# A change to a kernel

A Trainium2 kernel in Tile. Each change is traced through the code before it is run; then its result is given, and at the end why.

## The inputs

From the reference program:

~~~python
kernel_name = 'mk_sandwich_d1_jaxref_r8_a3af0e'
~~~

The reference program's inputs, by name, type and shape:

~~~text
L0_attn_x: float32 [1, 2048, 256]
L0_attn_Wq: float32 [256, 256]
L0_attn_Wk: float32 [256, 256]
L0_attn_Wv: float32 [256, 256]
L0_attn_Wo: float32 [256, 256]
L0_attn_conv_w: float32 [256, 1, 4]
L0_attn_conv_b: float32 [256]
L0_attn_Wig: float32 [256, 256]
L0_attn_big: float32 [256]
L0_attn_Wog: float32 [256, 256]
L0_attn_bog: float32 [256]
L0_attn_Wg: float32 [256, 16]
L0_attn_bg: float32 [16]
L0_attn_vnw: float32 [16]
L0_attn_vnb: float32 [16]
L0_attn_mnw: float32 [16]
L0_attn_mnb: float32 [16]
L0_attn_gnw: float32 [256]
L0_attn_gnb: float32 [256]
L0_attn_ln1w: float32 [256]
L0_attn_ln1b: float32 [256]
L0_attn_ln2w: float32 [256]
L0_attn_ln2b: float32 [256]
L0_attn_Wgate: float32 [256, 1024]
L0_attn_Wval: float32 [256, 1024]
L0_attn_Wout: float32 [1024, 256]
L0_ffn_router_w: float32 [8, 256]
L0_ffn_w_gate: float32 [8, 256, 176]
L0_ffn_w_up: float32 [8, 256, 176]
L0_ffn_w_down: float32 [8, 176, 256]
L0_ffn_sw_gate: float32 [256, 704]
L0_ffn_sw_up: float32 [256, 704]
L0_ffn_sw_down: float32 [704, 256]
L0_ffn_shared_gate_w: float32 [256]
~~~

## The kernel

This version passes the check below. Parts that the changes do not touch are left out, as marked.

~~~python
from contextlib import ExitStack
import concourse.bass as bass
import concourse.tile as tile
from concourse import mybir
from concourse.masks import make_identity, make_upper_triangular
from concourse._compat import with_exitstack
F32 = mybir.dt.float32
U32 = mybir.dt.uint32
I32 = mybir.dt.int32
AF = mybir.ActivationFunctionType
ALU = mybir.AluOpType
AX = mybir.AxisListType
SP, PE = mybir.EngineType.SP, mybir.EngineType.PE
P = 128
EPS = 1e-5
L2_EPS = 1e-12
TB = 256
TOPK = 2
@with_exitstack
def kernel_body(ctx: ExitStack, tc: tile.TileContext, a: dict, out: bass.AP):
    nc = tc.nc
    x = a["x"].rearrange("b t c -> (b t) c")
    y_out = out.rearrange("b t c -> (b t) c")
    T, C = x.shape
    H = a["Wg"].shape[1]
    D = C // H
    KC = C // P
    KCONV = a["conv_w"].shape[2]
    HALO = KCONV - 1
    FF = a["Wgate"].shape[1]
    NF = FF // P
    E, _, I = a["w_gate"].shape
    SI = a["sw_gate"].shape[1]
    GU = 2 * I
    WE = KC * GU + 2 * C
    NS = SI // P
    TAIL = SI - NS * P
    NT = TB // P
    NB = T // TB
    NH = NT * H
    NP = NT * TOPK
    assert T % TB == 0 and NT == 2 and KC == 2 and P < I <= 2 * P and TAIL == 64 and E == 8
    ES = T + P
    NR = T * TOPK // P + E - 1
    ROWS = E * ES + E * P
    const = ctx.enter_context(tc.tile_pool(name="const", bufs=1))
    wpool = ctx.enter_context(tc.tile_pool(name="weights", bufs=1))
    act = ctx.enter_context(tc.tile_pool(name="act", bufs=1))
    small = ctx.enter_context(tc.tile_pool(name="small", bufs=2))
    ps = ctx.enter_context(tc.tile_pool(name="ps", bufs=2, space=bass.MemoryType.PSUM))
    def psum(part):
        return ps.tile([P, 512], F32, tag=part, name=f"ps{part}")
    ident = const.tile([P, P], F32, name="ident")
    make_identity(nc, ident)
    ones = const.tile([P, P], F32, name="ones")
    nc.gpsimd.memset(ones, 1.0)
    earlier = const.tile([P, P], F32, name="earlier")
    make_upper_triangular(nc, earlier, diag=False)
    zeros = const.tile([P, C], F32, name="zeros")
    nc.gpsimd.memset(zeros, 0.0)
    count_i = const.tile([P, NR], I32, name="count_i")
    nc.gpsimd.iota(count_i, [[1, NR]], base=0, channel_multiplier=0)
    count = const.tile([P, NR], F32, name="count")
    nc.vector.tensor_copy(count, count_i)
    experts_iota = count[:, 0:E]
    first_rows = const.tile([P, E], F32, name="first_rows")
    nc.vector.tensor_scalar(first_rows, experts_iota, float(ES), None, ALU.mult)
    block_rows = const.tile([P, NR], F32, name="block_rows")
# ... lines 69 to 71 left out
    fs = tc.dram_tile([T, C], F32, name="fs")
    def in_tokens(ap, b):
        return ap[b * TB : (b + 1) * TB, :].rearrange("(n p) c -> p n c", p=P)
    x_tiles = {}
    def load_x(b):
        x_tiles[b] = act.tile([P, NT, C], F32, tag="x", name=f"x_{b}", bufs=NB)
        nc.sync.dma_start(x_tiles[b], in_tokens(x, b))
    load_x(0)
    names = ("ln1w", "ln1b", "ln2w", "ln2b", "conv_b", "gnw", "gnb", "big", "bog")
    setup = act.tile([P, NT, C], F32, tag="sqA", name="setup")
# ... lines 82 to 84 left out
    bg_raw = const.tile([1, H], F32, name="bg_raw")
    nc.sync.dma_start(bg_raw, a["bg"].unsqueeze(0))
    conv_w = const.tile([P, KC, KCONV], F32, name="conv_w")
    nc.sync.dma_start(conv_w, a["conv_w"].rearrange("(k p) o j -> p k (o j)", p=P))
    def in_rows(ap):
        return ap.rearrange("(k p) n -> p k n", p=P)
    w_qk = wpool.tile([P, KC, 2 * C], F32, name="w_qk")
    nc.sync.dma_start(w_qk[:, :, 0:C], in_rows(a["Wq"]))
    nc.sync.dma_start(w_qk[:, :, C:], in_rows(a["Wk"]))
    w_v = wpool.tile([P, KC, C], F32, name="w_v")
    nc.sync.dma_start(w_v, in_rows(a["Wv"]))
    load_x(1)
    w_io = wpool.tile([P, KC, 2 * C], F32, name="w_io")
    nc.sync.dma_start(w_io[:, :, 0:C], in_rows(a["Wig"]))
    nc.sync.dma_start(w_io[:, :, C:], in_rows(a["Wog"]))
    w_g_raw = const.tile([P, KC, H], F32, name="w_g_raw")
    nc.sync.dma_start(w_g_raw, in_rows(a["Wg"]))
    w_o = wpool.tile([P, KC, C], F32, name="w_o")
    nc.sync.dma_start(w_o, in_rows(a["Wo"]))
    head_rows = {}
    for nm in ("vnw", "vnb", "mnw", "mnb"):
        head_rows[nm] = const.tile([P, D], F32, name=nm)
# ... lines 107 to 110 left out
    w_gate = wpool.tile([P, KC, FF], F32, name="w_gate")
    nc.sync.dma_start(w_gate, in_rows(a["Wgate"]))
    w_val = wpool.tile([P, KC, FF], F32, name="w_val")
    nc.sync.dma_start(w_val, in_rows(a["Wval"]))
    w_out = wpool.tile([P, NF, C], F32, name="w_out")
# ... lines 116 to 118 left out
    s_gu = wpool.tile([P, KC, (2 * NS + 1) * P], F32, name="s_gu")
    for c0, c1, src in (
        (0, NS * P, a["sw_gate"][:, 0 : NS * P]),
        (NS * P, 2 * NS * P, a["sw_up"][:, 0 : NS * P]),
        (2 * NS * P, 2 * NS * P + TAIL, a["sw_up"][:, NS * P :]),
        (2 * NS * P + TAIL, (2 * NS + 1) * P, a["sw_gate"][:, NS * P :]),
    ):
        nc.sync.dma_start(s_gu[:, :, c0:c1], in_rows(src))
    s_down = wpool.tile([P, NS + 1, C], F32, name="s_down")
    nc.sync.dma_start(s_down[:, 0:NS, :], in_rows(a["sw_down"][0 : NS * P, :]))
    nc.sync.dma_start(s_down[0:TAIL, NS, :], a["sw_down"][NS * P :, :])
    m_w = wpool.tile([P, E * WE], F32, name="m_w")
# ... lines 131 to 143 left out
    bg_row = act.tile([P, NT, C], F32, tag="sqB", name="bg_row")[0:1, 0, :]
# ... lines 145 to 147 left out
    NV = len(names) + 1
    cols = const.tile([P, KC, NV], F32, name="cols")
    w_r = const.tile([P, KC, E + 1], F32, name="w_r")
    for src, dst, n in (
        (rows, cols[:, :, 0 : NV - 1], NV - 1), (bg_row, cols[:, :, NV - 1 :], 1), (r_rows, w_r, E + 1),
    ):
        pt = psum("S")
# ... lines 155 to 161 left out
    ln1w, ln1b, ln2w, ln2b, conv_b, gnw, gnb, big_h, bog_h, bg_h = (
        [cols[:, k, r : r + 1] for k in range(KC)] for r in range(NV)
    )
    w_g = wpool.tile([P, KC, C], F32, name="w_g")
# ... lines 166 to 169 left out
    wv_sum = const.tile([P, KC * H], F32, name="wv_sum")
# ... lines 171 to 173 left out
        wv_heads, wv_sum.unsqueeze(2).to_broadcast([P, KC * H, D]), -1.0 / D, wv_heads,
        ALU.mult, ALU.add,
    )
    def rsqrt(engine, part, y, t):
        w = small.tile(list(t.shape), F32, tag=f"rw{part}{t.shape[1]}", name="rw")
        engine.tensor_scalar(
            y.bitcast(I32), t.bitcast(I32), -0.5, float(0x5F3759DF), ALU.mult, ALU.add
        )
        for _ in range(3):
            engine.tensor_tensor(w, y, y, ALU.mult)
            if engine is nc.vector:
                engine.scalar_tensor_tensor(w, w, -0.5, t, ALU.mult, ALU.mult)
                engine.scalar_tensor_tensor(y, w, 1.5, y, ALU.add, ALU.mult)
            else:
                engine.tensor_tensor(w, w, t, ALU.mult)
                engine.tensor_scalar(w, w, -0.5, 1.5, ALU.mult, ALU.add)
                engine.tensor_tensor(y, y, w, ALU.mult)
    def stats(part, src):
        st = small.tile([P, NT, 6], F32, tag=f"st{part}", name="ln_st")
        mv = small.tile([P, NT, 2], F32, tag=f"mv{part}", name="ln_mv")
        for n in range(NT):
            nc.vector.bn_stats(st[:, n, :], src[:, n, :])
            nc.vector.bn_aggr(mv[:, n, :], st[:, n, :])
        return mv
    def normalize(dst, src, mv, rs):
        for n in range(NT):
            nc.vector.tensor_scalar(
                dst[:, n, :], src[:, n, :], mv[:, n, 0:1], rs[:, n : n + 1],
                ALU.subtract, ALU.mult,
            )
    def layernorm(part, dst, src, engine):
        mv = stats(part, src)
        va = small.tile([P, NT], F32, tag=f"va{part}", name="ln_va")
        rs = small.tile([P, NT], F32, tag=f"rs{part}", name="ln_rs")
        engine.tensor_scalar(va, mv[:, :, 1], EPS, None, ALU.add)
        rsqrt(engine, part, rs, va)
        normalize(dst, src, mv, rs)
    def heads(t):
        return t.rearrange("p n (h d) -> p (n h) d", d=D)
    def per_head(s):
        return s.unsqueeze(2).to_broadcast([P, NH, D])
    def over_heads(row):
        return row.unsqueeze(1).to_broadcast([P, NH, D])
    def center(dst, src):
        total = small.tile([P, NH], F32, tag="hn_sum", name="hn_sum")
        nc.vector.tensor_reduce(total, heads(src), AX.X, ALU.add)
        nc.vector.scalar_tensor_tensor(
            heads(dst), per_head(total), -1.0 / D, heads(src), ALU.mult, ALU.add
        )
    def sum_squares(part, dst, t):
        sq = act.tile([P, NT, C], F32, tag=f"sq{part}", name="sq")
        nc.scalar.activation(sq, t, AF.Square)
        nc.vector.tensor_reduce(dst, heads(sq), AX.X, ALU.add)
    def to_channels(part, src):
        pt = psum(part)
        for k in range(KC):
            for n in range(NT):
                nc.tensor.transpose(
                    pt[:, k * TB + n * P : k * TB + (n + 1) * P], src[:, n, k * P : (k + 1) * P],
                    ident,
                )
        return pt.rearrange("p (k t) -> p k t", k=KC)
    def product(po, lhs, rhs):
        for i in range(len(lhs)):
            nc.tensor.matmul(po, lhs[i], rhs[i], start=(i == 0), stop=(i == len(lhs) - 1))
    def tok(n):
        return slice(n * P, (n + 1) * P)
    live = [{} for _ in range(NB)]
    halo, last = [None], [None]
    def project(b):
        xt = x_tiles[b]
        mv = stats("A", xt)
        sc = small.tile([P, 2 * NT], F32, tag="sc", name=f"sc_{b}")
        va = small.tile([P, 2 * NT], F32, tag="va", name=f"va_{b}")
        nc.gpsimd.tensor_scalar(va[:, 0:NT], mv[:, :, 1], EPS, None, ALU.add)
        nc.gpsimd.tensor_scalar(va[:, NT:], mv[:, :, 1], 1.0 + EPS, EPS * EPS, ALU.mult, ALU.add)
        rsqrt(nc.gpsimd, "A", sc, va)
        inner = sc[:, NT:]
        ln = act.tile([P, NT, C], F32, tag="ln1", name=f"ln1_{b}", bufs=3)
        normalize(ln, xt, mv, inner)
        back = small.tile([P, NT], F32, tag="back", name=f"back_{b}", bufs=3)
        nc.gpsimd.tensor_tensor(back, va[:, NT:], inner, ALU.mult)
        nc.gpsimd.tensor_tensor(back, back, sc[:, 0:NT], ALU.mult)
        yield
        hT = act.tile([P, KC, HALO + TB], F32, tag="hT", name=f"hT_{b}", bufs=2)
        if halo[0] is None:
            nc.gpsimd.memset(hT[:, :, 0:HALO], 0.0)
        else:
            nc.gpsimd.tensor_copy(hT[:, :, 0:HALO], halo[0][:, :, TB : TB + HALO])
        pt = to_channels("A", ln)
        for k in range(KC):
            nc.scalar.activation(
# ... lines 266 to 269 left out
        xc = act.tile([P, KC, TB], F32, tag="xc", name=f"xc_{b}")
# ... lines 271 to 281 left out
        q = act.tile([P, NT, C], F32, tag="q", name=f"q_{b}", bufs=2)
        k_ = act.tile([P, NT, C], F32, tag="k", name=f"k_{b}")
        v = act.tile([P, NT, C], F32, tag="v", name=f"v_{b}")
        lhs = [[hT[:, k, HALO + n * P : HALO + (n + 1) * P] for k in range(KC)] for n in range(NT)]
        ss = small.tile([P, 3, NH], F32, tag="ss", name=f"ss_{b}")
        for j, (dst, w) in enumerate(
            ((q, w_qk[:, :, 0:C]), (k_, w_qk[:, :, C:]), (v, w_v))
        ):
            po = psum("A")
            for n in range(NT):
                product(po[:, n * C : (n + 1) * C], lhs[n], [w[:, k, :] for k in range(KC)])
            po = po.rearrange("p (n c) -> p n c", n=NT)
            nc.scalar.copy(dst, po)
            sum_squares("A", ss[:, j, :], dst)
            yield
        nc.vector.tensor_scalar(ss[:, 1, :], ss[:, 1, :], 4.0, 4.0 * L2_EPS, ALU.mult, ALU.add)
        nc.vector.tensor_scalar(ss[:, 2, :], ss[:, 2, :], 1.0 / D, EPS, ALU.mult, ALU.add)
        rkv = small.tile([P, 2 * NH], F32, tag="rkv", name=f"rkv_{b}")
        rsqrt(nc.vector, "A", rkv, ss[:, 1:3, :].rearrange("p j n -> p (j n)"))
        eq = small.tile([P, NH], F32, tag="eq", name=f"eq_{b}", bufs=3)
        nc.gpsimd.tensor_scalar(eq, ss[:, 0, :], D * EPS, D * EPS * L2_EPS, ALU.mult, ALU.add)
        yield
        nc.vector.tensor_tensor(heads(v), heads(v), per_head(rkv[:, NH:]), ALU.mult)
        nc.gpsimd.tensor_tensor(heads(v), heads(v), over_heads(head_rows["vnw"]), ALU.mult)
        nc.gpsimd.tensor_tensor(heads(v), heads(v), over_heads(head_rows["vnb"]), ALU.add)
        nc.vector.tensor_tensor(heads(k_), heads(k_), per_head(rkv[:, 0:NH]), ALU.mult)
        nc.vector.tensor_tensor(v, v, k_, ALU.mult)
        yield
        gates = []
        for j, (w, bias) in enumerate(((w_io, big_h), (w_io, bog_h), (w_g, bg_h))):
            t = act.tile([P, KC, TB], F32, tag=f"gate{j}", name=f"gate{j}_{b}", bufs=2)
            po = psum("A")
            for m in range(KC):
# ... lines 315 to 319 left out
                nc.scalar.activation(
                    t[:, m, :], po[:, m * TB : (m + 1) * TB], AF.Tanh, bias=bias[m], scale=0.5
                )
            gates.append(t)
            yield
        ti, to, gamma = gates
        nc.gpsimd.tensor_scalar(gamma, gamma, 0.5, 0.5, ALU.mult, ALU.add)
        pt = to_channels("A", v)
        nc.vector.scalar_tensor_tensor(ti, ti, 1.0, pt, ALU.add, ALU.mult)
        live[b].update(u=ti, to=to, gamma=gamma, q=q, eq=eq, ln=ln, back=back)
    def remember(b):
        t = live[b]
        mem = act.tile([P, KC, TB], F32, tag="mem", name=f"mem_{b}", bufs=2)
        for k in range(KC):
            nc.vector.tensor_tensor_scan(
                mem[:, k, :], t["gamma"][:, k, :], t["u"][:, k, :],
                0.0 if last[0] is None else last[0][:, k, TB - 1 : TB], ALU.mult, ALU.add,
            )
        last[0] = mem
        yield
        pt = psum("B")
        for n in range(NT):
            for k in range(KC):
                nc.tensor.transpose(
                    pt[:, n * C + k * P : n * C + (k + 1) * P], mem[:, k, tok(n)], ident
                )
        o = act.tile([P, NT, C], F32, tag="o", name=f"o_{b}")
        center(o, pt.rearrange("p (n c) -> p n c", n=NT))
        sm = small.tile([P, NH], F32, tag="sm", name=f"sm_{b}")
        rm = small.tile([P, NH], F32, tag="rm", name=f"rm_{b}")
        sum_squares("B", sm, o)
        nc.vector.tensor_scalar(sm, sm, 1.0 / D, EPS, ALU.mult, ALU.add)
        rsqrt(nc.vector, "B", rm, sm)
        yield
        nc.vector.tensor_tensor(heads(o), heads(o), per_head(rm), ALU.mult)
        nc.gpsimd.tensor_tensor(heads(o), heads(o), over_heads(head_rows["mnw"]), ALU.mult)
        nc.gpsimd.tensor_tensor(heads(o), heads(o), over_heads(head_rows["mnb"]), ALU.add)
        nc.vector.tensor_tensor(o, o, t["q"], ALU.mult)
        yield
        center(o, o)
        s2 = small.tile([P, NH], F32, tag="sm", name=f"s2_{b}")
        r2 = small.tile([P, NH], F32, tag="rm", name=f"r2_{b}")
        sum_squares("B", s2, o)
        nc.vector.tensor_tensor(s2, s2, t["eq"], ALU.add)
        rsqrt(nc.vector, "B", r2, s2)
        nc.vector.tensor_tensor(heads(o), heads(o), per_head(r2), ALU.mult)
        yield
        pt = to_channels("B", o)
        oT = act.tile([P, KC, TB], F32, tag="oT", name=f"oT_{b}")
        for k in range(KC):
            nc.scalar.activation(oT[:, k, :], pt[:, k, :], AF.Identity, bias=gnb[k], scale=gnw[k])
        nc.vector.scalar_tensor_tensor(oT, t["to"], 1.0, oT, ALU.add, ALU.mult)
        yield
        po = psum("B")
        h1 = act.tile([P, NT, C], F32, tag="h1", name=f"h1_{b}", bufs=2)
        for n in range(NT):
            pn = po[:, n * C : (n + 1) * C]
            product(pn, [oT[:, k, tok(n)] for k in range(KC)], [w_o[:, k, :] for k in range(KC)])
            nc.vector.scalar_tensor_tensor(
                h1[:, n, :], t["ln"][:, n, :], t["back"][:, n : n + 1], pn, ALU.mult, ALU.add
            )
        t["h1"] = h1
    def perceptron(b):
        t = live[b]
        y, h1 = x_tiles[b], t["h1"]
        ln = act.tile([P, NT, C], F32, tag="ln2", name=f"ln2_{b}")
        layernorm("M", ln, h1, nc.vector)
        yield
        h2T = act.tile([P, KC, TB], F32, tag="h2T", name=f"h2T_{b}")
        pt = to_channels("M", ln)
        for k in range(KC):
            nc.scalar.activation(
                h2T[:, k, :], pt[:, k, :], AF.Identity, bias=ln2b[k], scale=ln2w[k]
            )
        yield
        hid = act.tile([P, NF, TB], F32, tag="hid", name=f"hid_{b}")
        rhs = [h2T[:, k, :] for k in range(KC)]
        for f in range(NF):
            po = psum("M")
            product(po[:, 0:TB], [w_gate[:, k, tok(f)] for k in range(KC)], rhs)
            product(po[:, TB:], [w_val[:, k, tok(f)] for k in range(KC)], rhs)
            nc.scalar.activation(hid[:, f, :], po[:, 0:TB], AF.Silu)
            nc.vector.tensor_tensor(hid[:, f, :], hid[:, f, :], po[:, TB:], ALU.mult)
            yield
        po = psum("M")
        for n in range(NT):
            product(
                po[:, n * C : (n + 1) * C],
                [hid[:, f, tok(n)] for f in range(NF)], [w_out[:, f, :] for f in range(NF)],
            )
            yield
        nc.vector.tensor_tensor(h1, h1, po.rearrange("p (n c) -> p n c", n=NT), ALU.add)
        layernorm("M", h1, h1, nc.vector)
        nc.gpsimd.tensor_tensor(y, y, h1, ALU.add)
    scatters = []
    masks = const.tile([P, NB, NP, E], F32, name="masks")
    rows_f = const.tile([P, NB, NP], F32, name="rows_f")
    seen = const.tile([P, 2, E], F32, name="seen")
    nc.gpsimd.memset(seen, 0.0)
    def apart(inst, others):
        for other in others:
            tc.declare_no_dep(inst, other, reason="every pair and every padding has its own rows")
        others.append(inst)
    def after(inst, others):
        for other in others:
            tc.add_manual_dep(
                inst, other.name,
                mybir.DependencyInfo(mybir.DependencyClass.Sync, mybir.DependencyReason.DATA),
                reason="reads rows that it may have written",
            )
    def route(b):
        t = live[b]
        ln = act.tile([P, NT, C], F32, tag="ln3", name=f"ln3_{b}", bufs=2)
        layernorm("R", ln, x_tiles[b], nc.vector)
        yield
        yT = act.tile([P, KC, TB], F32, tag="yT", name=f"yT_{b}", bufs=4)
        nc.scalar.copy(yT, to_channels("M", ln))
        yield
        po = psum("M")
        for n in range(NT):
            product(
                po[:, n * 16 : n * 16 + E + 1],
                [yT[:, k, tok(n)] for k in range(KC)], [w_r[:, k, :] for k in range(KC)],
            )
        lg = small.tile([P, NT, E + 1], F32, tag="lg", name=f"lg_{b}")
# ... lines 445 to 448 left out
        top = small.tile([P, NT, E], F32, tag="top", name=f"top_{b}")
        idx = small.tile([P, NT, E], U32, tag="idx", name=f"idx_{b}")
# ... lines 451 to 453 left out
        idf = small.tile([P, NT, TOPK], F32, tag="idf", name=f"idf_{b}")
# ... lines 455 to 462 left out
        chosen = small.tile([P, NT, E], F32, tag="chosen", name=f"chosen_{b}")
# ... lines 464 to 470 left out
        rank = small.tile([P, NT, E], F32, tag="rank", name=f"rank_{b}")
# ... lines 472 to 475 left out
        at = small.tile([P, NT, TOPK, E], F32, tag="at", name=f"at_{b}")
# ... lines 477 to 484 left out
        rows = small.tile([P, NP], I32, tag="rows", name=f"rows_{b}")
# ... lines 486 to 494 left out
        th = small.tile([P, NT, 2], F32, tag="th", name=f"th_{b}")
        nc.vector.tensor_tensor(th[:, :, 0], top[:, :, 0], top[:, :, 1], ALU.subtract)
        nc.vector.tensor_copy(th[:, :, 1], lg[:, :, E])
        nc.scalar.activation(th, th, AF.Tanh, scale=0.5)
        wt = small.tile([P, NT, 3], F32, tag="wt", name=f"wt_{b}", bufs=NB)
        nc.gpsimd.tensor_scalar(wt[:, :, 0], th[:, :, 0], 0.5, 0.5, ALU.mult, ALU.add)
        nc.gpsimd.tensor_scalar(wt[:, :, 1], th[:, :, 0], -0.5, 0.5, ALU.mult, ALU.add)
        nc.gpsimd.tensor_scalar(wt[:, :, 2], th[:, :, 1], 0.5, 0.5, ALU.mult, ALU.add)
        t.update(yT=yT, wt=wt)
    def shared(b):
        t = live[b]
        rhs = [t["yT"][:, k, :] for k in range(KC)]
        hid = act.tile([P, NS + 1, TB], F32, tag="shid", name=f"shid_{b}")
        def chunk(c):
            return [s_gu[:, k, c * P : (c + 1) * P] for k in range(KC)]
        for f in range(NS + 1):
            po = psum("S")
            if f < NS:
                product(po[:, 0:TB], chunk(f), rhs)
                product(po[:, TB:], chunk(NS + f), rhs)
                nc.scalar.activation(hid[:, f, :], po[:, 0:TB], AF.Silu)
                nc.vector.tensor_tensor(hid[:, f, :], hid[:, f, :], po[:, TB:], ALU.mult)
            else:
                product(po[:, 0:TB], chunk(2 * NS), rhs)
                nc.scalar.activation(hid[0:TAIL, f, :], po[TAIL:, 0:TB], AF.Silu)
                nc.vector.tensor_tensor(
                    hid[0:TAIL, f, :], hid[0:TAIL, f, :], po[0:TAIL, 0:TB], ALU.mult
                )
            yield
        po = psum("S")
        f_ = act.tile([P, NT, C], F32, tag="f", name=f"f_{b}", bufs=2)
        for n in range(NT):
            pn = po[:, n * C : (n + 1) * C]
            product(
                pn, [hid[:, f, tok(n)] for f in range(NS)] + [hid[0:TAIL, NS, tok(n)]],
                [s_down[:, f, :] for f in range(NS)] + [s_down[0:TAIL, NS, :]],
            )
            nc.scalar.activation(f_[:, n, :], pn, AF.Copy, scale=t["wt"][:, n, 2:3])
            yield
        nc.sync.dma_start(in_tokens(fs, b), f_)
    for e in range(E):
        r0 = E * ES + e * P
        scatters.append(nc.sync.dma_start(xs[r0 : r0 + P, :], zeros).ins)
    def tables():
        pc = psum("M")
        nc.tensor.matmul(pc[:, 0:E], ones, seen[:, 0, :], start=True, stop=True)
        n_e = small.tile([P, E], F32, tag="n_e", name="n_e", bufs=1)
        nc.vector.tensor_copy(n_e, pc[:, 0:E])
        pad_i = small.tile([P, E], I32, tag="pad_i", name="pad_i", bufs=1)
        nc.vector.tensor_tensor(pad_i, n_e, first_rows, ALU.add)
        steps = T // P
        shape = [P, E, steps]
        full = act.tile(shape, F32, tag="gate0", name="full", bufs=2)
        nc.vector.tensor_tensor(
            full, n_e.unsqueeze(2).to_broadcast(shape),
            block_rows[:, 0:steps].unsqueeze(1).to_broadcast(shape), ALU.is_gt,
        )
        blocks = small.tile([P, E], F32, tag="blocks", name="blocks", bufs=1)
        nc.vector.tensor_reduce(blocks, full, AX.X, ALU.add)
        ends = small.tile([P, E], F32, tag="ends", name="ends", bufs=1)
        nc.vector.tensor_tensor_scan(ends, ones[:, 0:E], blocks, 0.0, ALU.mult, ALU.add)
        shape = [P, NR, E]
        past = act.tile(shape, F32, tag="gate1", name="past", bufs=2)
        nc.vector.tensor_tensor(
            past, ends.unsqueeze(1).to_broadcast(shape), count.unsqueeze(2).to_broadcast(shape),
            ALU.is_le,
        )
        of = small.tile([P, NR], F32, tag="of", name="of", bufs=1)
        nc.vector.tensor_reduce(of, past, AX.X, ALU.add)
        nc.vector.tensor_tensor(past, past, blocks.unsqueeze(1).to_broadcast(shape), ALU.mult)
        start = small.tile([P, NR], F32, tag="start", name="start", bufs=1)
        nc.vector.tensor_reduce(start, past, AX.X, ALU.add)
        nc.vector.scalar_tensor_tensor(start, start, -float(P), block_rows, ALU.mult, ALU.add)
        row_i = small.tile([P, NR], I32, tag="row_i", name="row_i", bufs=1)
        nc.vector.scalar_tensor_tensor(row_i, of, float(ES), start, ALU.mult, ALU.add)
        off_i = small.tile([P, NR], I32, tag="off_i", name="off_i", bufs=1)
        nc.vector.tensor_scalar(off_i, of, float(E - 1), float(WE), ALU.min, ALU.mult)
        move = small.tile([P, E], F32, tag="move", name="move", bufs=1)
        nc.vector.tensor_tensor(move, ends, blocks, ALU.subtract)
        nc.vector.scalar_tensor_tensor(move, move, float(P), first_rows, ALU.mult, ALU.subtract)
        moves = act.tile([P, NB * NP, E], F32, tag="gate0", name="moves", bufs=2)
        nc.vector.tensor_tensor(
            moves, masks.rearrange("p b j e -> p (b j) e"),
            move.unsqueeze(1).to_broadcast([P, NB * NP, E]), ALU.mult,
        )
        to_row = small.tile([P, NB * NP], F32, tag="to_row", name="to_row", bufs=1)
        nc.vector.tensor_reduce(to_row, moves, AX.X, ALU.add)
        back_i = small.tile([P, NB * NP], I32, tag="back_i", name="back_i", bufs=1)
        nc.vector.tensor_tensor(back_i, to_row, rows_f.rearrange("p b j -> p (b j)"), ALU.add)
        return pad_i, row_i, off_i, back_i
    why = "counted on the chip from masks, and within the tables' sizes by their construction"
    def number(ap, engine, most):
        return nc.values_load(
            ap, engines=(engine,), min_val=0, max_val=most, skip_runtime_bounds_check_because=why
        )
    def fill(pad_i):
        for e in range(E):
            at = number(pad_i[0:1, e : e + 1], SP, ROWS - P)
            apart(nc.sync.dma_start(xs[bass.ds(at, P), :], zeros).ins, scatters)
    def routed(i, row_i, off_i):
        at = number(row_i[0:1, i : i + 1], SP, ROWS - P)
        xb = act.tile([P, C], F32, tag="ln1", name=f"xb_{i}", bufs=3)
        after(nc.sync.dma_start(xb, xs[bass.ds(at, P), :]).ins, scatters)
        pt = psum("A")
        for k in range(KC):
            nc.tensor.transpose(pt[:, tok(k)], xb[:, tok(k)], ident)
        xT = act.tile([P, KC, P], F32, tag="hT", name=f"xT_{i}", bufs=2)
        nc.vector.tensor_copy(xT, pt[:, 0 : KC * P].rearrange("p (k t) -> p k t", k=KC))
        yield
        off = number(off_i[0:1, i : i + 1], PE, (E - 1) * WE)
        po = psum("M")
        product(
            po[:, 0:GU], [xT[:, k, :] for k in range(KC)],
            [m_w[:, bass.ds(off + k * GU, GU)] for k in range(KC)],
        )
        h = act.tile([P, I], F32, tag="gate0", name=f"h_{i}", bufs=2)
        nc.scalar.activation(h, po[:, 0:I], AF.Silu)
        nc.vector.tensor_tensor(h, h, po[:, I:GU], ALU.mult)
        yield
        pt = psum("B")
        nc.tensor.transpose(pt[:, 0:P], h[:, 0:P], ident)
        nc.tensor.transpose(pt[0 : I - P, P : 2 * P], h[:, P:I], ident)
        hT = act.tile([P, 2, P], F32, tag="gate1", name=f"hT_{i}", bufs=2)
        nc.scalar.copy(hT[:, 0, :], pt[:, 0:P])
        nc.vector.tensor_copy(hT[0 : I - P, 1, :], pt[0 : I - P, P : 2 * P])
        yield
        po = psum("B")
        product(
            po[:, 0:C], [hT[:, 0, :], hT[0 : I - P, 1, :]],
            [m_w[:, bass.ds(off + KC * GU, C)], m_w[0 : I - P, bass.ds(off + KC * GU + C, C)]],
        )
        yb = act.tile([P, C], F32, tag="gate2", name=f"yb_{i}", bufs=2)
        nc.scalar.copy(yb, po[:, 0:C])
        nc.sync.dma_start(ys[i * P : (i + 1) * P, :], yb)
    def finish(b, back_i):
        wt = live[b]["wt"]
        g = [
            act.tile([P, NT, C], F32, tag=tag, name=f"g_{b}", bufs=2) for tag in ("q", "mem")
        ]
        for n in range(NT):
            for j in range(TOPK):
                c = b * NP + n * TOPK + j
                nc.gpsimd.indirect_dma_start(
                    out=g[j][:, n, :], out_offset=None, in_=ys,
                    in_offset=bass.IndirectOffsetOnAxis(ap=back_i[:, c : c + 1], axis=0),
                )
        f_ = act.tile([P, NT, C], F32, tag="h1", name=f"f2_{b}", bufs=2)
        nc.sync.dma_start(f_, in_tokens(fs, b))
        for n in range(NT):
            for j in range(TOPK):
                nc.vector.scalar_tensor_tensor(
                    f_[:, n, :], g[j][:, n, :], wt[:, n, j : j + 1], f_[:, n, :],
                    ALU.mult, ALU.add,
                )
        layernorm("R", f_, f_, nc.vector)
        nc.gpsimd.tensor_tensor(f_, f_, x_tiles[b], ALU.add)
        nc.sync.dma_start(in_tokens(y_out, b), f_)
    def side_by_side(parts):
        turns = [
            ((i + 0.5) / steps, order, part)
            for order, (part, steps) in enumerate(parts)
            for i in range(steps)
        ]
        for _, _, part in sorted(turns, key=lambda t: t[:2]):
            next(part, None)
        for part, _ in parts:
            for _ in part:
                pass
    KEPT, LATE = 2, 1
    for i in range(NB + 3):
        parts = []
        if i >= 3:
            parts.append((route(i - 3), 6))
        if 1 <= i <= NB:
            parts.append((remember(i - 1), 6))
        if i < NB:
            parts.append((project(i), 11))
        if 2 <= i <= NB + 1:
            parts.append((perceptron(i - 2), NF + 5))
        if i >= 3 + KEPT:
            parts.append((shared(i - 3 - KEPT), NS + 4))
        side_by_side(parts)
    pad_i, row_i, off_i, back_i = tables()
    fill(pad_i)
    side_by_side([(shared(b), NS + 4) for b in range(NB - KEPT, NB - LATE)])
    steps = [routed(i, row_i, off_i) for i in range(NR)]
    for i in range(NR + 3):
        for lag in range(4):
            if 0 <= i - lag < NR:
                next(steps[i - lag], None)
    side_by_side([(shared(b), NS + 4) for b in range(NB - LATE, NB)])
    for b in range(NB):
        finish(b, back_i)
_ATTN = [
    "x", "Wq", "Wk", "Wv", "Wo", "conv_w", "conv_b", "Wig", "big", "Wog", "bog", "Wg", "bg",
    "vnw", "vnb", "mnw", "mnb", "gnw", "gnb", "ln1w", "ln1b", "ln2w", "ln2b",
    "Wgate", "Wval", "Wout",
]
_FFN = [
    "router_w", "w_gate", "w_up", "w_down", "sw_gate", "sw_up", "sw_down", "shared_gate_w",
]
_INS = {f"L0_attn_{n}": n for n in _ATTN} | {f"L0_ffn_{n}": n for n in _FFN}
_OUT_SHAPE = (1, 2048, 256)
def kernel(**inputs):
# ... lines 699 to 703 left out
    for name, short in _INS.items():
        v = _np.ascontiguousarray(inputs[name])
        arrays[f"in_{name}_dram"] = v
        args[short] = nc.dram_tensor(
            f"in_{name}_dram", v.shape, mybir.dt.from_np(v.dtype), kind="ExternalInput"
        ).ap()
    out = nc.dram_tensor("out_dram", _OUT_SHAPE, F32, kind="ExternalOutput").ap()
# ... lines 711 to 715 left out
~~~

## The check

Each version is built for the chip and then run in the instruction-level simulator with its race detector on. The run must end, and the outputs must be finite and agree with the reference within bounds. A version can fail by a data race, a semaphore race, a deadlock, NaN or inf, wrong values, a read of memory that it has not written, or a refusal by the build. The simulator fills memory that was never written with NaN and refuses most reads of bytes that still belong to an earlier tile. Tile gives a tile its slot at its first write; tiles of one tag take their slots in the order in which the code first writes them, while other ready work may be reordered; a deadlock over slots is found when the kernel is built.

## Change 1, to the kernel above

~~~diff
--- before.py
+++ after.py
@@ -49,11 +49,13 @@
     small = ctx.enter_context(tc.tile_pool(name="small", bufs=2))
     ps = ctx.enter_context(tc.tile_pool(name="ps", bufs=2, space=bass.MemoryType.PSUM))
     def psum(part):
-        return ps.tile([P, 512], F32, tag=part, name=f"ps{part}")
+        return ps.tile([P, 512], F32, tag=part, name=f"ps{part}", bufs=1 if part in "BS" else 2)
     ident = const.tile([P, P], F32, name="ident")
     make_identity(nc, ident)
     ones = const.tile([P, P], F32, name="ones")
     nc.gpsimd.memset(ones, 1.0)
+    neg_half = const.tile([P, NT], F32, name="neg_half")
+    nc.gpsimd.memset(neg_half, -0.5)
     earlier = const.tile([P, P], F32, name="earlier")
     make_upper_triangular(nc, earlier, diag=False)
     zeros = const.tile([P, C], F32, name="zeros")
@@ -174,20 +176,15 @@
         wv_heads, wv_sum.unsqueeze(2).to_broadcast([P, KC * H, D]), -1.0 / D, wv_heads,
         ALU.mult, ALU.add,
     )
-    def rsqrt(engine, part, y, t):
+    def rsqrt(part, y, t):
         w = small.tile(list(t.shape), F32, tag=f"rw{part}{t.shape[1]}", name="rw")
-        engine.tensor_scalar(
+        nc.vector.tensor_scalar(
             y.bitcast(I32), t.bitcast(I32), -0.5, float(0x5F3759DF), ALU.mult, ALU.add
         )
         for _ in range(3):
-            engine.tensor_tensor(w, y, y, ALU.mult)
-            if engine is nc.vector:
-                engine.scalar_tensor_tensor(w, w, -0.5, t, ALU.mult, ALU.mult)
-                engine.scalar_tensor_tensor(y, w, 1.5, y, ALU.add, ALU.mult)
-            else:
-                engine.tensor_tensor(w, w, t, ALU.mult)
-                engine.tensor_scalar(w, w, -0.5, 1.5, ALU.mult, ALU.add)
-                engine.tensor_tensor(y, y, w, ALU.mult)
+            nc.vector.tensor_tensor(w, y, y, ALU.mult)
+            nc.vector.scalar_tensor_tensor(w, w, -0.5, t, ALU.mult, ALU.mult)
+            nc.vector.scalar_tensor_tensor(y, w, 1.5, y, ALU.add, ALU.mult)
     def stats(part, src):
         st = small.tile([P, NT, 6], F32, tag=f"st{part}", name="ln_st")
         mv = small.tile([P, NT, 2], F32, tag=f"mv{part}", name="ln_mv")
@@ -195,19 +192,22 @@
             nc.vector.bn_stats(st[:, n, :], src[:, n, :])
             nc.vector.bn_aggr(mv[:, n, :], st[:, n, :])
         return mv
-    def normalize(dst, src, mv, rs):
-        for n in range(NT):
-            nc.vector.tensor_scalar(
-                dst[:, n, :], src[:, n, :], mv[:, n, 0:1], rs[:, n : n + 1],
-                ALU.subtract, ALU.mult,
-            )
-    def layernorm(part, dst, src, engine):
-        mv = stats(part, src)
-        va = small.tile([P, NT], F32, tag=f"va{part}", name="ln_va")
+    def scale_of(part, mv):
         rs = small.tile([P, NT], F32, tag=f"rs{part}", name="ln_rs")
-        engine.tensor_scalar(va, mv[:, :, 1], EPS, None, ALU.add)
-        rsqrt(engine, part, rs, va)
-        normalize(dst, src, mv, rs)
+        nb = small.tile([P, NT], F32, tag=f"nb{part}", name="ln_nb")
+        nc.gpsimd.tensor_scalar(rs, mv[:, :, 1], EPS, None, ALU.add)
+        nc.gpsimd.tensor_tensor(rs, rs, neg_half[:, 0:NT], ALU.pow)
+        nc.vector.scalar_tensor_tensor(nb, mv[:, :, 0], -1.0, rs, ALU.mult, ALU.mult)
+        return rs, nb
+    def normalize(dst, src, rs, nb):
+        for n in range(NT):
+            nc.scalar.activation(
+                dst[:, n, :], src[:, n, :], AF.Identity, bias=nb[:, n : n + 1],
+                scale=rs[:, n : n + 1],
+            )
+    def layernorm(part, dst, src):
+        rs, nb = scale_of(part, stats(part, src))
+        normalize(dst, src, rs, nb)
     def heads(t):
         return t.rearrange("p n (h d) -> p (n h) d", d=D)
     def per_head(s):
@@ -240,21 +240,27 @@
         return slice(n * P, (n + 1) * P)
     live = [{} for _ in range(NB)]
     halo, last = [None], [None]
+    def enter(b):
+        xt = x_tiles[b]
+        mv = stats("L", xt)
+        sc = small.tile([P, 2, NT], F32, tag="sc", name=f"sc_{b}")
+        va = small.tile([P, NT], F32, tag="va", name=f"va_{b}")
+        nc.gpsimd.tensor_scalar(va, mv[:, :, 1], 1.0 + EPS, EPS * EPS, ALU.mult, ALU.add)
+        nc.gpsimd.tensor_tensor(sc[:, 1, :], va, neg_half[:, 0:NT], ALU.pow)
+        inner = sc[:, 1, :]
+        nb = small.tile([P, NT], F32, tag="nbL", name=f"nb_{b}")
+        nc.vector.scalar_tensor_tensor(nb, mv[:, :, 0], -1.0, inner, ALU.mult, ALU.mult)
+        ln = act.tile([P, NT, C], F32, tag="ln1", name=f"ln1_{b}", bufs=4)
+        normalize(ln, xt, inner, nb)
+        nc.gpsimd.tensor_scalar(sc[:, 0, :], mv[:, :, 1], EPS, None, ALU.add)
+        nc.gpsimd.tensor_tensor(sc[:, 0, :], sc[:, 0, :], neg_half[:, 0:NT], ALU.pow)
+        back = small.tile([P, NT], F32, tag="back", name=f"back_{b}", bufs=4)
+        nc.gpsimd.tensor_tensor(back, va, inner, ALU.mult)
+        nc.gpsimd.tensor_tensor(back, back, sc[:, 0, :], ALU.mult)
+        live[b].update(ln=ln, back=back)
+        yield
     def project(b):
-        xt = x_tiles[b]
-        mv = stats("A", xt)
-        sc = small.tile([P, 2 * NT], F32, tag="sc", name=f"sc_{b}")
-        va = small.tile([P, 2 * NT], F32, tag="va", name=f"va_{b}")
-        nc.gpsimd.tensor_scalar(va[:, 0:NT], mv[:, :, 1], EPS, None, ALU.add)
-        nc.gpsimd.tensor_scalar(va[:, NT:], mv[:, :, 1], 1.0 + EPS, EPS * EPS, ALU.mult, ALU.add)
-        rsqrt(nc.gpsimd, "A", sc, va)
-        inner = sc[:, NT:]
-        ln = act.tile([P, NT, C], F32, tag="ln1", name=f"ln1_{b}", bufs=3)
-        normalize(ln, xt, mv, inner)
-        back = small.tile([P, NT], F32, tag="back", name=f"back_{b}", bufs=3)
-        nc.gpsimd.tensor_tensor(back, va[:, NT:], inner, ALU.mult)
-        nc.gpsimd.tensor_tensor(back, back, sc[:, 0:NT], ALU.mult)
-        yield
+        ln = live[b]["ln"]
         hT = act.tile([P, KC, HALO + TB], F32, tag="hT", name=f"hT_{b}", bufs=2)
         if halo[0] is None:
             nc.gpsimd.memset(hT[:, :, 0:HALO], 0.0)
@@ -297,7 +303,7 @@
         nc.vector.tensor_scalar(ss[:, 1, :], ss[:, 1, :], 4.0, 4.0 * L2_EPS, ALU.mult, ALU.add)
         nc.vector.tensor_scalar(ss[:, 2, :], ss[:, 2, :], 1.0 / D, EPS, ALU.mult, ALU.add)
         rkv = small.tile([P, 2 * NH], F32, tag="rkv", name=f"rkv_{b}")
-        rsqrt(nc.vector, "A", rkv, ss[:, 1:3, :].rearrange("p j n -> p (j n)"))
+        rsqrt("A", rkv, ss[:, 1:3, :].rearrange("p j n -> p (j n)"))
         eq = small.tile([P, NH], F32, tag="eq", name=f"eq_{b}", bufs=3)
         nc.gpsimd.tensor_scalar(eq, ss[:, 0, :], D * EPS, D * EPS * L2_EPS, ALU.mult, ALU.add)
         yield
@@ -326,7 +332,7 @@
         nc.gpsimd.tensor_scalar(gamma, gamma, 0.5, 0.5, ALU.mult, ALU.add)
         pt = to_channels("A", v)
         nc.vector.scalar_tensor_tensor(ti, ti, 1.0, pt, ALU.add, ALU.mult)
-        live[b].update(u=ti, to=to, gamma=gamma, q=q, eq=eq, ln=ln, back=back)
+        live[b].update(u=ti, to=to, gamma=gamma, q=q, eq=eq)
     def remember(b):
         t = live[b]
         mem = act.tile([P, KC, TB], F32, tag="mem", name=f"mem_{b}", bufs=2)
@@ -349,7 +355,7 @@
         rm = small.tile([P, NH], F32, tag="rm", name=f"rm_{b}")
         sum_squares("B", sm, o)
         nc.vector.tensor_scalar(sm, sm, 1.0 / D, EPS, ALU.mult, ALU.add)
-        rsqrt(nc.vector, "B", rm, sm)
+        rsqrt("B", rm, sm)
         yield
         nc.vector.tensor_tensor(heads(o), heads(o), per_head(rm), ALU.mult)
         nc.gpsimd.tensor_tensor(heads(o), heads(o), over_heads(head_rows["mnw"]), ALU.mult)
@@ -361,7 +367,7 @@
         r2 = small.tile([P, NH], F32, tag="rm", name=f"r2_{b}")
         sum_squares("B", s2, o)
         nc.vector.tensor_tensor(s2, s2, t["eq"], ALU.add)
-        rsqrt(nc.vector, "B", r2, s2)
+        rsqrt("B", r2, s2)
         nc.vector.tensor_tensor(heads(o), heads(o), per_head(r2), ALU.mult)
         yield
         pt = to_channels("B", o)
@@ -371,46 +377,54 @@
         nc.vector.scalar_tensor_tensor(oT, t["to"], 1.0, oT, ALU.add, ALU.mult)
         yield
         po = psum("B")
-        h1 = act.tile([P, NT, C], F32, tag="h1", name=f"h1_{b}", bufs=2)
+        h1 = act.tile([P, NT, C], F32, tag="h1", name=f"h1_{b}", bufs=3)
         for n in range(NT):
             pn = po[:, n * C : (n + 1) * C]
             product(pn, [oT[:, k, tok(n)] for k in range(KC)], [w_o[:, k, :] for k in range(KC)])
             nc.vector.scalar_tensor_tensor(
                 h1[:, n, :], t["ln"][:, n, :], t["back"][:, n : n + 1], pn, ALU.mult, ALU.add
             )
-        t["h1"] = h1
+        yield
+        ln = act.tile([P, NT, C], F32, tag="ln2", name=f"ln2_{b}")
+        layernorm("B", ln, h1)
+        yield
+        h2T = act.tile([P, KC, TB], F32, tag="h2T", name=f"h2T_{b}", bufs=2)
+        pt = to_channels("B", ln)
+        for k in range(KC):
+            nc.scalar.activation(
+                h2T[:, k, :], pt[:, k, :], AF.Identity, bias=ln2b[k], scale=ln2w[k]
+            )
+        t.update(h1=h1, h2T=h2T)
     def perceptron(b):
         t = live[b]
         y, h1 = x_tiles[b], t["h1"]
-        ln = act.tile([P, NT, C], F32, tag="ln2", name=f"ln2_{b}")
-        layernorm("M", ln, h1, nc.vector)
-        yield
-        h2T = act.tile([P, KC, TB], F32, tag="h2T", name=f"h2T_{b}")
-        pt = to_channels("M", ln)
-        for k in range(KC):
-            nc.scalar.activation(
-                h2T[:, k, :], pt[:, k, :], AF.Identity, bias=ln2b[k], scale=ln2w[k]
-            )
-        yield
-        hid = act.tile([P, NF, TB], F32, tag="hid", name=f"hid_{b}")
-        rhs = [h2T[:, k, :] for k in range(KC)]
+        rhs = [t["h2T"][:, k, :] for k in range(KC)]
+        totals = [psum("D")[:, 0:C] for _ in range(NT)]
+        hids = []
+        def down(f):
+            for n in range(NT):
+                nc.tensor.matmul(
+                    totals[n], hids[f][:, tok(n)], w_out[:, f, :],
+                    start=(f == 0), stop=(f == NF - 1),
+                )
         for f in range(NF):
             po = psum("M")
             product(po[:, 0:TB], [w_gate[:, k, tok(f)] for k in range(KC)], rhs)
             product(po[:, TB:], [w_val[:, k, tok(f)] for k in range(KC)], rhs)
-            nc.scalar.activation(hid[:, f, :], po[:, 0:TB], AF.Silu)
-            nc.vector.tensor_tensor(hid[:, f, :], hid[:, f, :], po[:, TB:], ALU.mult)
+            hid = act.tile([P, TB], F32, tag="hid", name=f"hid_{b}_{f}", bufs=4)
+            nc.scalar.activation(hid, po[:, 0:TB], AF.Silu)
+            nc.vector.tensor_tensor(hid, hid, po[:, TB:], ALU.mult)
+            hids.append(hid)
+            if f:
+                down(f - 1)
             yield
-        po = psum("M")
-        for n in range(NT):
-            product(
-                po[:, n * C : (n + 1) * C],
-                [hid[:, f, tok(n)] for f in range(NF)], [w_out[:, f, :] for f in range(NF)],
-            )
-            yield
-        nc.vector.tensor_tensor(h1, h1, po.rearrange("p (n c) -> p n c", n=NT), ALU.add)
-        layernorm("M", h1, h1, nc.vector)
+        down(NF - 1)
+        yield
+        for n in range(NT):
+            nc.vector.tensor_tensor(h1[:, n, :], h1[:, n, :], totals[n], ALU.add)
+        layernorm("M", h1, h1)
         nc.gpsimd.tensor_tensor(y, y, h1, ALU.add)
+    KEEP_FROM, LATE_FROM = 4, 5
     scatters = []
     masks = const.tile([P, NB, NP, E], F32, name="masks")
     rows_f = const.tile([P, NB, NP], F32, name="rows_f")
@@ -430,9 +444,9 @@
     def route(b):
         t = live[b]
         ln = act.tile([P, NT, C], F32, tag="ln3", name=f"ln3_{b}", bufs=2)
-        layernorm("R", ln, x_tiles[b], nc.vector)
-        yield
-        yT = act.tile([P, KC, TB], F32, tag="yT", name=f"yT_{b}", bufs=4)
+        layernorm("R", ln, x_tiles[b])
+        yield
+        yT = act.tile([P, KC, TB], F32, tag="yT", name=f"yT_{b}", bufs=NB - KEEP_FROM + 1)
         nc.scalar.copy(yT, to_channels("M", ln))
         yield
         po = psum("M")
@@ -501,14 +515,24 @@
         nc.gpsimd.tensor_scalar(wt[:, :, 1], th[:, :, 0], -0.5, 0.5, ALU.mult, ALU.add)
         nc.gpsimd.tensor_scalar(wt[:, :, 2], th[:, :, 1], 0.5, 0.5, ALU.mult, ALU.add)
         t.update(yT=yT, wt=wt)
-    def shared(b):
+    late = {
+        "g0": ("q", "q", "sqA", "k", "o", "ln2", "h2T", "gate0"),
+        "g1": ("mem", "mem", "sqB", "v", "oT", "h2T", "xc", "gate1"),
+        "f": ("h1", "h1", "h1", "ln3", "ln3", "f", "f", "ln1"),
+    }
+    bufs = {"q": 2, "mem": 2, "h1": 3, "ln3": 2, "f": 2, "ln1": 4, "h2T": 2, "gate0": 2, "gate1": 2}
+    part_of = {}
+    def late_tile(kind, b):
+        tag = late[kind][b]
+        return act.tile([P, NT, C], F32, tag=tag, name=f"{kind}_{b}", bufs=bufs.get(tag, 1))
+    def shared(b, banks="S"):
         t = live[b]
         rhs = [t["yT"][:, k, :] for k in range(KC)]
         hid = act.tile([P, NS + 1, TB], F32, tag="shid", name=f"shid_{b}")
         def chunk(c):
             return [s_gu[:, k, c * P : (c + 1) * P] for k in range(KC)]
         for f in range(NS + 1):
-            po = psum("S")
+            po = psum(banks[f % len(banks)])
             if f < NS:
                 product(po[:, 0:TB], chunk(f), rhs)
                 product(po[:, TB:], chunk(NS + f), rhs)
@@ -521,8 +545,10 @@
                     hid[0:TAIL, f, :], hid[0:TAIL, f, :], po[0:TAIL, 0:TB], ALU.mult
                 )
             yield
-        po = psum("S")
-        f_ = act.tile([P, NT, C], F32, tag="f", name=f"f_{b}", bufs=2)
+        po = psum(banks[-1])
+        f_ = part_of[b] = late_tile("f", b) if b >= KEEP_FROM else act.tile(
+            [P, NT, C], F32, tag="f", name=f"f_{b}", bufs=2
+        )
         for n in range(NT):
             pn = po[:, n * C : (n + 1) * C]
             product(
@@ -531,7 +557,8 @@
             )
             nc.scalar.activation(f_[:, n, :], pn, AF.Copy, scale=t["wt"][:, n, 2:3])
             yield
-        nc.sync.dma_start(in_tokens(fs, b), f_)
+        if b < KEEP_FROM:
+            nc.sync.dma_start(in_tokens(fs, b), f_)
     for e in range(E):
         r0 = E * ES + e * P
         scatters.append(nc.sync.dma_start(xs[r0 : r0 + P, :], zeros).ins)
@@ -593,7 +620,7 @@
             apart(nc.sync.dma_start(xs[bass.ds(at, P), :], zeros).ins, scatters)
     def routed(i, row_i, off_i):
         at = number(row_i[0:1, i : i + 1], SP, ROWS - P)
-        xb = act.tile([P, C], F32, tag="ln1", name=f"xb_{i}", bufs=3)
+        xb = act.tile([P, C], F32, tag="ln1", name=f"xb_{i}", bufs=4)
         after(nc.sync.dma_start(xb, xs[bass.ds(at, P), :]).ins, scatters)
         pt = psum("A")
         for k in range(KC):
@@ -618,7 +645,7 @@
         nc.scalar.copy(hT[:, 0, :], pt[:, 0:P])
         nc.vector.tensor_copy(hT[0 : I - P, 1, :], pt[0 : I - P, P : 2 * P])
         yield
-        po = psum("B")
+        po = psum("D")
         product(
             po[:, 0:C], [hT[:, 0, :], hT[0 : I - P, 1, :]],
             [m_w[:, bass.ds(off + KC * GU, C)], m_w[0 : I - P, bass.ds(off + KC * GU + C, C)]],
@@ -626,11 +653,12 @@
         yb = act.tile([P, C], F32, tag="gate2", name=f"yb_{i}", bufs=2)
         nc.scalar.copy(yb, po[:, 0:C])
         nc.sync.dma_start(ys[i * P : (i + 1) * P, :], yb)
-    def finish(b, back_i):
-        wt = live[b]["wt"]
-        g = [
-            act.tile([P, NT, C], F32, tag=tag, name=f"g_{b}", bufs=2) for tag in ("q", "mem")
-        ]
+    def bring(b):
+        if b < KEEP_FROM:
+            part_of[b] = late_tile("f", b)
+            nc.sync.dma_start(part_of[b], in_tokens(fs, b))
+    def gather(b, back_i):
+        g = [late_tile(f"g{j}", b) for j in range(TOPK)]
         for n in range(NT):
             for j in range(TOPK):
                 c = b * NP + n * TOPK + j
@@ -638,15 +666,16 @@
                     out=g[j][:, n, :], out_offset=None, in_=ys,
                     in_offset=bass.IndirectOffsetOnAxis(ap=back_i[:, c : c + 1], axis=0),
                 )
-        f_ = act.tile([P, NT, C], F32, tag="h1", name=f"f2_{b}", bufs=2)
-        nc.sync.dma_start(f_, in_tokens(fs, b))
+        return g
+    def finish(b, g):
+        wt, f_ = live[b]["wt"], part_of[b]
         for n in range(NT):
             for j in range(TOPK):
                 nc.vector.scalar_tensor_tensor(
                     f_[:, n, :], g[j][:, n, :], wt[:, n, j : j + 1], f_[:, n, :],
                     ALU.mult, ALU.add,
                 )
-        layernorm("R", f_, f_, nc.vector)
+        layernorm("R", f_, f_)
         nc.gpsimd.tensor_tensor(f_, f_, x_tiles[b], ALU.add)
         nc.sync.dma_start(in_tokens(y_out, b), f_)
     def side_by_side(parts):
@@ -660,31 +689,52 @@
         for part, _ in parts:
             for _ in part:
                 pass
-    KEPT, LATE = 2, 1
+    enter_0 = enter(0)
+    for _ in enter_0:
+        pass
     for i in range(NB + 3):
         parts = []
         if i >= 3:
             parts.append((route(i - 3), 6))
         if 1 <= i <= NB:
-            parts.append((remember(i - 1), 6))
+            parts.append((remember(i - 1), 8))
         if i < NB:
-            parts.append((project(i), 11))
+            parts.append((project(i), 10))
+        if i + 1 < NB:
+            parts.append((enter(i + 1), 1))
         if 2 <= i <= NB + 1:
-            parts.append((perceptron(i - 2), NF + 5))
-        if i >= 3 + KEPT:
-            parts.append((shared(i - 3 - KEPT), NS + 4))
+            parts.append((perceptron(i - 2), NF + 2))
+        b = i - 3 - (NB - KEEP_FROM)
+        if b >= 0:
+            parts.append((shared(b), NS + 4))
         side_by_side(parts)
     pad_i, row_i, off_i, back_i = tables()
     fill(pad_i)
-    side_by_side([(shared(b), NS + 4) for b in range(NB - KEPT, NB - LATE)])
+    for b in range(KEEP_FROM, LATE_FROM):
+        side_by_side([(shared(b, "MAS"), NS + 4)])
     steps = [routed(i, row_i, off_i) for i in range(NR)]
     for i in range(NR + 3):
         for lag in range(4):
             if 0 <= i - lag < NR:
                 next(steps[i - lag], None)
-    side_by_side([(shared(b), NS + 4) for b in range(NB - LATE, NB)])
     for b in range(NB):
-        finish(b, back_i)
+        bring(b)
+    def finishes():
+        gathered = [gather(0, back_i), gather(1, back_i)]
+        for b in range(NB):
+            if b + 2 < NB:
+                gathered.append(gather(b + 2, back_i))
+            if b == LATE_FROM:
+                yield
+                yield
+                yield
+                yield
+            finish(b, gathered[b])
+            yield
+    def lates():
+        for b in range(LATE_FROM, NB):
+            yield from shared(b, "MAS")
+    side_by_side([(lates(), (NB - LATE_FROM) * (NS + 3)), (finishes(), NB + 4)])
 _ATTN = [
     "x", "Wq", "Wk", "Wv", "Wo", "conv_w", "conv_b", "Wig", "big", "Wog", "bog", "Wg", "bg",
     "vnw", "vnb", "mnw", "mnb", "gnw", "gnb", "ln1w", "ln1b", "ln2w", "ln2b",
~~~

### Trace

1. The hunks, in the diff's order.
 - `psum`: tags B and S get 1 buffer, others 2; a tag D appears later.
 - `neg_half`: new const `[P, NT]`, memset on GpSimd.
 - `rsqrt`: VectorE only.
 - `scale_of`, `normalize`, `layernorm`: power −0.5 on GpSimd, tags `rs*`, `nb*`; normalizing moves to ScalarE with bias and scale columns.
 - `enter`: the head of `project` moved out; `ln1` and `back` go to 4 buffers.
 - `remember`: takes over LN2 and `h2T` (2 buffers); `h1` goes to 3.
 - `perceptron`: two D accumulators, per-chunk `hid` with 4 buffers.
 - `route`: `yT` gets 5 buffers.
 - `late`, `late_tile`, `shared`: reused tags, bank rotation; parts kept in SBUF for b >= 4.
 - `routed`: `xb` 4 buffers, last product in D.
 - `bring`, `gather`, `finish`: the old `finish` split.
 - Driver: new rounds; `lates` and `finishes` run through `side_by_side`.

2. PSUM count. Tags A 2, M 2, D 2, B 1, S 1 make 8 tiles of `[P, 512]` F32, 2 KiB each. The Trainium skill's PSUM page gives 8 banks of 2 KiB per partition, so it fits exactly.

3. Can one-buffer B block? In `remember`, each B tile is consumed (`center`, the `oT` activations, the `h1` add, the `h2T` activations) before the next is first written. In `routed`, B holds only the `h` transposes, read by the two copies. S in `shared` is read by Silu and the multiply before reuse. No cycle appears.

4. D accumulators. `totals` takes two tiles in two banks; `down(0)` writes both with `start=(f == 0)`. One group per bank, so neither start clears the other's bits. `down(f - 1)` follows chunk f, and `down(NF - 1)` closes before the adds. At most two `hid` chunks are pending against 4 slots. Closes.

5. New operands. `neg_half` is written before use and its shape `[P, 2]` matches. GpSimd touches only SBUF in `scale_of` and `enter`. ScalarE takes per-partition bias and scale pointers, and −mean·rs as bias with rs as scale equals (x−mean)·rs. `sc[:, 1, :]` and `sc[:, 0, :]` are written before the reads for `back`. The `h1` adds have one PSUM input each. The skill does not say whether GpSimd's `tensor_tensor` takes `ALU.pow`; no printed line decides it.

6. Rounds. `enter(0)` runs before round 0; round i adds `enter(i + 1)`, so `project(i)` finds `live[i]["ln"]`. `ln1` live in round 4: ln1_3 (remember), ln1_4, ln1_5, three of 4 slots. `h2T_b` is made in round b+1 and read in round b+2, two slots. `remember` has 7 yields and 8 turns. `load_x` for b >= 2 lies in unprinted lines.

7. `yT`. In round 7, route(4) writes yT_4 in the fifth slot while shared(0) reads yT_0; round 8 needs yT_0 released, and shared(0) ended in round 7. Round 10 runs shared(3), leaving yT_4 to yT_7. Closes.

8. Reused tags. `late_tile` uses 2 KiB tiles and `bufs.get(tag, 1)`, agreeing with the counts elsewhere. On `ln3`, f_4 then f_3 follow ln3_6 and ln3_7, whose readers are done. f_0 to f_2 use the three `h1` slots; f_5 and f_6 use `f`, freed by the `fs` stores. f_7 takes an `ln1` slot after an `xb` tile. On `h2T`, g1_5 precedes g0_6. Slots are available.

9. Is every kept part written before `finish` reads it? `finish(b)` reads `part_of[b]`. For b = 4 shared ran earlier; for b < 4 `bring` loads it. For b = 5, 6, 7 the writer is `lates()`, interleaved by `side_by_side`, so the traced order is the program order and must be counted.

10. Turns of `finishes`, 12 in all (`NB + 4`). Turns 1 to 5 do finish(0) to finish(4). Turn 6 does gather(7) and stops at the first bare `yield`; turns 7, 8, 9 stop at the other three. Turn 10 does finish(5), turn 11 finish(6), turn 12 finish(7). Sort keys: 9.5/12 = 0.792, 10.5/12 = 0.875, 11.5/12 = 0.958.

11. Turns of `lates`: each `shared` yields NS+1 times for chunks and twice for `n`, so NS+3, and the total 3(NS+3) matches the driver. For shared(7), `f_[:, 0, :]` is written at the next-to-last turn and `f_[:, 1, :]` at the last, key (3NS+8.5)/(3NS+9).

12. `SI = NS*128 + 64`. At NS = 1 the last key is 11.5/12, a tie that order 0 wins. At NS = 2 it is 14.5/15 = 0.967, already after 0.958. At NS = 5 (SI = 704, a plausible width for C = 256) there are 24 turns: n = 0 at 22.5/24 = 0.9375, n = 1 at 23.5/24 = 0.979. The three-bank rotation "MAS" over NS+1 chunks also suggests more than two chunks. So the order becomes: f_7 n = 0 written, finish(7), f_7 n = 1 written.

13. The earlier parts: with NS = 5, shared(5) writes its last half at 7.5/24 = 0.31 before 0.792, and shared(6) at 15.5/24 = 0.65 before 0.875. Those two close; only b = 7 does not.

14. What finish(7) does. For n = 1, `nc.vector.scalar_tensor_tensor(f_[:, n, :], g[j][:, n, :], ..., f_[:, n, :], ...)` takes `f_[:, 1, :]` as input. Its slot was given at the n = 0 write, but these 1 KiB per partition have no write in program order before the read. Could Tile's tracking make the read wait? Dependencies follow traced order, so the later `nc.scalar.activation(f_[:, 1, :], pn, AF.Copy, ...)` is instead held behind finish's accesses. The bytes belong to whatever the `ln1` slot held before, or were never written. The drain loop in `side_by_side` comes too late to help.

15. Forecast. The gather, PSUM and slot reuses close. The remaining fault follows from trace order and does not depend on the schedule: for NS from 2 to 8, finish(7) reads the second half of f_7 before its write is issued. The simulator should refuse that read before any output comparison. Residual doubt lies in NS: 1 would escape by the tie.

Verdict before the run: it reads memory that it has not written, or goes out of bounds (chance of passing: 12 in 100).

### Result

The version read memory that it had not written, or went out of bounds.

~~~text
RuntimeError: Attempt to read data for sbuf tensor f_7_5275 (id: 881) accessed memory that's potentially conflicting with
  - ln1_7_2232 (line 253, id: 422)
~~~

## Trying a fix

Step 14 found this fault: `finish(7)` reads `f_[:, 1, :]` before `lates()` writes it. The message's f_7 lies in the `ln1` slot, whose unwritten second half still belongs to ln1_7. The last finish must follow all of `lates()`; fewer timed turns leave it to the drain.

~~~diff
--- before.py
+++ after.py
@@ -735,5 +735,5 @@
         for b in range(LATE_FROM, NB):
             yield from shared(b, "MAS")
-    side_by_side([(lates(), (NB - LATE_FROM) * (NS + 3)), (finishes(), NB + 4)])
+    side_by_side([(lates(), (NB - LATE_FROM) * (NS + 3)), (finishes(), NB + 3)])
 _ATTN = [
     "x", "Wq", "Wk", "Wv", "Wo", "conv_w", "conv_b", "Wig", "big", "Wog", "bog", "Wg", "bg",
~~~

With 11 timed turns, `finish(5)` and `finish(6)` fall at 9.5/11 and 10.5/11, past the two-thirds mark by which shared(6) ends. The twelfth turn, `finish(7)`, runs in the drain, which empties `lates()` first, whatever NS is. No tile or bank is added. The remaining risk is a fault the stopped run hid, such as numerical accuracy of the last outputs or a late slot reuse; the reuses appear sound, so passing is likely. Chance of passing: 88 in 100.

The patched version passed the check.

The run confirms that the patched order passes the check; it was not run on a chip. The patch cures the fault: `finish(7)` is traced after both halves of f_7 are written. It takes `finish(7)` out of the timed turns and moves eight of the other eleven turns slightly later among those of `lates()`. `finish(5)` and `finish(6)` still follow their producers by turn arithmetic alone, which holds here for every NS; a direct tie between producer and reader would be sturdier there.

## Why change 1 failed

Bytes must be written in traced order before they are read; the rule comes from the code and the message. `side_by_side` orders its timed turns by fractions of turns, and for b = 5, 6, 7 nothing ties `finish(b)` to the end of `shared(b, "MAS")`. Before the change, every `shared` ended before the `finish` loop.

The result on a chip would be wrong (not run): by the code's order the last 128 tokens are computed from stale bytes.

The trace in hindsight. The forecast was right. Steps 10 to 14 decided it. Step 12 rested on a guess for NS ("a plausible width"), though the input list gives SI = 704. The failing result rules out NS = 1, and also NS above 9, where `part_of[7]` would be missing when `finish(7)` is traced. It also chooses among step 14's owners: the bytes were ln1_7's. The patched version's pass settles the doubt about GpSimd's `ALU.pow`: it builds and gives values within the check's bounds.

To carry over. When a change interleaves two generators by fractional turns, compute the turn of each producer's last write and each consumer's first read, for the last block too; Tile orders accesses as they are traced and cannot make a read wait for a write issued later.
